# A change to a kernel

A Trainium2 kernel in raw Bass. Each change is traced through the code before it is run; then its result is given, and at the end why.

## The inputs

From the reference program:

~~~python
kernel_name = 'mk_flamingo_gated_d4_seqx_r8_f85d6c'
~~~

The reference program's inputs, by name, type and shape:

~~~text
x: float32 [128, 64, 128]
ctx_1024: float32 [128, 64, 128]
g_xattn: float32 [4]
g_ffn: float32 [4]
L0_xattn_gamma_x: float32 [128]
L0_xattn_beta_x: float32 [128]
L0_xattn_gamma_l: float32 [128]
L0_xattn_beta_l: float32 [128]
L0_xattn_Wq: float32 [128, 512]
L0_xattn_Wkv: float32 [128, 1024]
L0_xattn_Wo: float32 [512, 128]
L0_ffn_gate_w: float32 [8, 128]
L0_ffn_We: float32 [8, 128, 128]
L1_xattn_ln1_g: float32 [128]
L1_xattn_ln1_b: float32 [128]
L1_xattn_ln2_g: float32 [128]
L1_xattn_ln2_b: float32 [128]
L1_xattn_Wq: float32 [128, 128]
L1_xattn_Wk: float32 [128, 128]
L1_xattn_Wv: float32 [128, 128]
L1_xattn_Wfc: float32 [128, 128]
L1_ffn_W_fc: float32 [512, 128]
L1_ffn_W_proj: float32 [128, 512]
L2_xattn_Wk: float32 [128, 128]
L2_xattn_Wv: float32 [128, 128]
L2_xattn_bv: float32 [128]
L2_xattn_Wq: float32 [128, 128]
L2_xattn_bq: float32 [128]
L2_xattn_Wo: float32 [128, 128]
L2_xattn_bo: float32 [128]
L2_ffn_Wr: float32 [128, 8]
L2_ffn_br: float32 [8]
L2_ffn_W1: float32 [8, 128, 192]
L2_ffn_b1: float32 [8, 192]
L2_ffn_W2: float32 [8, 192, 128]
L2_ffn_b2: float32 [8, 128]
L3_xattn_WQ: float32 [128, 128]
L3_xattn_WK: float32 [128, 128]
L3_xattn_WV: float32 [128, 128]
L3_ffn_w_gate: float32 [384, 128]
L3_ffn_w_up: float32 [384, 128]
L3_ffn_w_down: float32 [128, 384]
~~~

## The kernel

This version passes the check below. Parts that the changes do not touch are left out, as marked.

~~~python
from contextlib import ExitStack
import concourse.bass as bass
from concourse import mybir
ALU = mybir.AluOpType
ACT = mybir.ActivationFunctionType
AX = mybir.AxisListType
F32 = mybir.dt.float32
I16 = mybir.dt.int16
U16 = mybir.dt.uint16
U32 = mybir.dt.uint32
P = 128
SEQ = 64
D = 128
PAIR = P // SEQ
EPS = 1e-5
EXPERTS = 8
GROUP = 4
GCOLS = GROUP * P
# ... lines 19 to 37 left out
        self.idx, self.par = idx, par
# ... lines 39 to 43 left out
    def __init__(self, sem, per=1, base=0):
        self.sem, self.per, self.base = sem, per, base
# ... lines 46 to 52 left out
    def at(self, t):
        return self.sems[t.par]
# ... lines 55 to 57 left out
        for sem in self.sems:
# ... lines 59 to 62 left out
class Kit:
    def __init__(self, nc, ctx, args, out):
# ... lines 65 to 69 left out
        self.arena = self.sb("arena", [P, 30720])
        self.taken, self.fronts, self.sems, self.counted = 0, {}, {}, {}
        self.ident = self.konst[:, C_IDENT:C_IDENT + P]
# ... lines 73 to 80 left out
        self.z1T_dram = nc.dram_tensor("z1T_scratch", [self.T, P, P], F32, kind="Internal").ap()
# ... lines 82 to 84 left out
    def sem(self, name):
        return self.ctx.enter_context(self.nc.semaphore(name))
# ... lines 87 to 91 left out
        sem, base = self.shared_sem(name)
# ... lines 93 to 96 left out
    def transfers(self, n, name, per=1):
        (even, base), (odd, _) = (self.shared_sem(name + side) for side in ("_even", "_odd"))
# ... lines 99 to 103 left out
    def take(self, cols):
        a = self.arena[:, self.taken:self.taken + cols]
        self.taken += cols
        assert self.taken <= 30720, self.taken
        return a
# ... lines 109 to 136 left out
def prepare(k):
    nc, a, ps = k.nc, k.a, k.psum
# ... lines 139 to 158 left out
    k.wr2, k.br2 = sb("wr2", [P, EXPERTS]), sb("br2", [P, EXPERTS])
    k.w1s, k.w1tail = sb("w1s", [P, EXPERTS, P]), sb("w1tail", [P, EXPERTS // 2, P])
    k.w2a, k.w2b = sb("w2a", [P, EXPERTS, D]), sb("w2b", [P, EXPERTS // 2, D])
    k.b1c, k.b2r = sb("b1c", [P, CHUNKS2]), sb("b2r", [EXPERTS, D])
# ... lines 163 to 172 left out
    loads = [
        (k.konst[:, :], a["shape_constants"]),
        (gates_raw[:, 0:4], a["g_xattn"].partition_broadcast(P)),
        (gates_raw[:, 4:8], a["g_ffn"].partition_broadcast(P)),
# ... lines 177 to 183 left out
        (k.wr2[:, :], a["L2_ffn_Wr"]), (k.br2[:, :], a["L2_ffn_br"].partition_broadcast(P)),
# ... lines 185 to 209 left out
    loads.append((k.b2r[:, :], a["L2_ffn_b2"]))
# ... lines 211 to 220 left out
    def scalar(act):
# ... lines 222 to 226 left out
        act.activation(k.spike_gate[:, :], k.gates[:, 5:6], ACT.Copy, scale=1.0 / SPIKE_STEPS).then_inc(gates_ready, 1)
        act.wait_ge(turned, 1)
        for dst, src in ((k.wfc1[:, :], ps[:, 0, :]), (k.wpr1[:, :, :].rearrange("p c d -> p (c d)"), ps[:, 1, :]),
                         (woT, ps[:, 2, 0:D]), (k.wg0[:, :], ps[:, 2, 2 * D:2 * D + EXPERTS]),
                         (k.b1c[:, :], ps[:, 2, 3 * D:3 * D + CHUNKS2])):
            act.activation(dst, src, ACT.Copy).then_inc(turned_sb, 1)
        act.wait_ge(gates_ready, 1)
        act.activation(k.B[1][:, :], ps[:, 2, D:2 * D], ACT.Copy, scale=k.gates[:, 3:4]).then_inc(turned_sb, 1)
        act.wait_ge(turned, 2)
        for i, w in enumerate((k.wup3, k.wgt3, k.wdn3)):
            act.activation(w[:, :, :].rearrange("p c d -> p (c d)"), ps[:, 3 + i, 0:3 * D], ACT.Copy).then_inc(turned_sb, 1)
        act.wait_ge(folded, 1)
        act.activation(k.A[0][:, :], ps[:, 6, 0:D], ACT.Copy).then_inc(folded_sb, 1)
        act.activation(k.A[1][:, :], ps[:, 6, D:2 * D], ACT.Copy).then_inc(folded_sb, 1)
        act.activation(k.bqk[:, :], ps[:, 6, 2 * D:2 * D + 1], ACT.Copy).then_inc(folded_sb, 1)
        act.wait_ge(folded, 2)
        act.activation(k.B[0][:, :], ps[:, 7, 0:D], ACT.Copy, scale=k.gates[:, 2:3]).then_inc(folded_sb, 1)
        act.activation(k.bout[:, :], ps[:, 7, D:2 * D], ACT.Copy, scale=k.gates[:, 2:3]).then_inc(folded_sb, 1)
# ... lines 245 to 263 left out
    def tensor(pe):
        all_loaded(pe)
        for c in range(4):
            pe.transpose(ps[:, 0, c * P:(c + 1) * P], fc_raw[:, c * D:(c + 1) * D], k.ident)
            pe.transpose(ps[:, 1, c * P:(c + 1) * P], pr_raw[:, c * P:(c + 1) * P], k.ident)
        pe.transpose(ps[:, 2, 0:D], w2_raw[:, 3 * D:4 * D], k.ident)
        pe.transpose(ps[:, 2, D:2 * D], w3_raw[:, 2 * D:3 * D], k.ident)
# ... lines 271 to 278 left out
        for w in range(3):
            for c in range(3):
                flat = q_deq[:, w].rearrange("p b i -> p (b i)")[:, c * P:(c + 1) * P]
                mm = pe.transpose(ps[:, 3 + w, c * P:(c + 1) * P], flat, k.ident)
# ... lines 283 to 298 left out
def attention0(k, no):
    nc, ps, T = k.nc, k.psum, k.T
# ... lines 301 to 303 left out
    two = lambda n: [k.take(n) for _ in range(2)]
    cin, zh = two(D), two(D)
    Z = [z.rearrange("p (b s i) -> p b s i", b=PAIR, s=2) for z in (k.take(2 * P) for _ in range(3))]
# ... lines 307 to 312 left out
    low, total, rec = (k.take(H0).rearrange("p (o c) -> p o c", o=2) for _ in range(3))
# ... lines 314 to 354 left out
    def tensor(pe):
        k.ready(pe)
        def body(at):
# ... lines 358 to 400 left out
            if t := at(2):
                pe.wait_ge(*f["xhat_ready"](t))
                pe.wait_ge(*s["zhat"](t))
                pe.transpose(ps[:, XT, 2 * P:3 * P], k.xh[:, t.par, :], k.ident)
                pe.transpose(ps[:, XT, 3 * P:4 * P], zh[t.par], k.ident).then_inc(f["xT_psum"].sem, 1)
# ... lines 406 to 410 left out
            if t := at(0):
                for b in range(PAIR):
# ... lines 413 to 419 left out
                    for c in range(HPAIRS):
                        mm = pe.transpose(ps[:, b, c * P:(c + 1) * P], prob[:, b, c * P:(c + 1) * P], k.ident)
# ... lines 422 to 489 left out
    def scalar(act):
# ... lines 491 to 497 left out
        def body(at):
            if t := at(1):
# ... lines 500 to 502 left out
                act.activation(kc, ps[:, 0, :], ACT.Copy).then_inc(s["kc"].sem, 1)
            if t := at(0):
                weights(t, 0)
            if t := at(-1):
                act.wait_ge(*s["av"](t))
                act.activation(oT, ps[:, AV, :], ACT.Copy).then_inc(s["ot_sb"].sem, 1)
            if t := at(0):
                weights(t, 1)
            if t := at(1):
                act.wait_ge(*s["q_psum"](t))
                act.activation(QT.rearrange("p c b i -> p (c b i)"), ps[:, 3, :], ACT.Copy, scale=HD0 ** -0.5)\
                    .then_inc(s["q_sb"].sem, 1)
                act.wait_ge(*s["k_psum"](t))
                act.activation(KT[:, :, 1], ps[:, 1, :].rearrange("p (c b i) -> p c b i", c=HPAIRS, b=PAIR),
                               ACT.Copy).then_inc(s["klat"].sem, 1)
            if t := at(0):
                for n in range(2):
                    act.wait_ge(*s["v_psum"](t, n + 1))
                    act.activation(V[:, n], ps[:, V0 + n, :], ACT.Copy).then_inc(s["v_sb"].sem, 1)
                    act.wait_ge(*s["pt_psum"](t, n + 1))
                    act.activation(probT[:, n].rearrange("p c n -> p (c n)"), ps[:, n, :], ACT.Copy)\
# ... lines 524 to 528 left out
class Route:
    OPS = 2 * GROUP + 3
    def __init__(self, k):
        self.k = k
        self.score = k.take(GROUP * EXPERTS).rearrange("p (j e) -> p j e", j=GROUP)
# ... lines 534 to 536 left out
        self.hit = [k.take(GROUP * EXPERTS).rearrange("p (j e) -> p j e", j=GROUP) for _ in range(2)]
        self.done = k.sig(k.T // GROUP, "routed", self.OPS)
    def run(self, dve, g):
        k, wide = self.k, [P, GROUP, EXPERTS]
        for j in range(GROUP):
            dve.max(self.best[:, j], self.score[:, j]).then_inc(self.done.sem, 1)
        dve.wait_ge(*self.done(g, GROUP))
        k.hold(dve)
        for j in range(GROUP):
            dve.max_index(self.where[:, j], self.best[:, j], self.score[:, j]).then_inc(self.done.sem, 1)
# ... lines 547 to 553 left out
def group_front(k, f, xTg, bank, twice=False):
# ... lines 555 to 581 left out
    def pe_part(pe, g):
# ... lines 583 to 585 left out
        for j in range(GROUP):
            mm = pe.transpose(k.psum[:, bank, j * P:(j + 1) * P], k.xh[:, j, :], k.ident)
        mm.then_inc(f["xT_psum"].sem, 1)
    def act_part(act, g):
        act.wait_ge(*f["xT_psum"](g))
        act.activation(xTg[g.par], k.psum[:, bank, :], ACT.Copy).then_inc(f["xT_sb"].sem, 1)
# ... lines 592 to 596 left out
class Combine:
    def __init__(self, k, f, experts, extra=False):
        self.k, self.f, self.experts, self.extra = k, f, experts, extra
        some = lambda slots, n: [k.take(n) for _ in range(slots)]
        self.scaled, self.pairs = some(2, 4 * D), some(2, 2 * D)
        self.rest, self.half = some(GROUP, D), some(2, D)
        self.s = k.sigs(k.T, dict(y_psum=1, scaled=4, summed=3 if extra else 2, acc=4))
    def scalar(self, act, g, j, coef, bank):
# ... lines 605 to 608 left out
        for i, e in enumerate(self.experts[1]):
            act.activation(self.scaled[t.par][:, i * D:(i + 1) * D], self.k.psum[:, bank, i * D:(i + 1) * D],
                           ACT.Copy, scale=coef[:, j, e:e + 1]).then_inc(s["scaled"].sem, 1)
    def gpsimd(self, pool, g, j, extra=None):
        s, t = self.s, sub(g, j)
        sc, pair, rest = self.scaled[t.par], self.pairs[t.par], self.rest[j]
        pool.wait_ge(*s["scaled"](t))
# ... lines 616 to 623 left out
    def vector(self, dve, g, j, coef, bank):
        s, t = self.s, sub(g, j)
        x, half = self.k.x[:, t.idx, :], self.half[t.par]
        def add(i, into, base):
            e = self.experts[0][i]
            return dve.scalar_tensor_tensor(out=into, in0=self.k.psum[:, bank, i * D:(i + 1) * D],
                                            scalar=coef[:, j, e:e + 1], in1=base, op0=ALU.mult, op1=ALU.add)
# ... lines 631 to 645 left out
def experts0(k, no):
    ps, G = k.psum, k.T // GROUP
# ... lines 648 to 650 left out
    xT = [k.take(GCOLS) for _ in range(LIVE)]
    xs = [v.rearrange("p (e n) -> p e n", e=EXPERTS) for v in (k.take(EXPERTS * GCOLS) for _ in range(2))]
    spread = [v.rearrange("p (j e n) -> p e j n", j=GROUP, e=EXPERTS)
              for v in (k.take(EXPERTS * GCOLS) for _ in range(2))]
# ... lines 655 to 659 left out
    coef = [k.take(GROUP * EXPERTS) for _ in range(2)]
    coefT = [k.take(P) for _ in range(2)]
    shift = k.take(GROUP)
    COLS = GROUP * EXPERTS
    XT, LOGITS, COEFT, OUT = 0, 1, 2, 3
    s = k.sigs(G, dict(shift=1, l_psum=1, l_sb=1, gap=1, share=2, part=1, coef=1, ct_psum=1, ct_sb=1, scaled=EXPERTS,
                       out_psum=1))
    coef_dram = k.nc.dram_tensor("coef0_scratch", [G, COLS, P], F32, kind="Internal").ap()
    coef_stored, coef_spread = k.transfers(G, "coef_stored"), k.transfers(G, "coef_spread")
    d_front, p_front, t_front, _ = group_front(k, f, None, XT)
    wide = [P, GROUP, EXPERTS]
    by_tile = lambda v: v.rearrange("p (j n) -> p j n", j=GROUP)
    def rows_of(g):
        return k.x[:, g.idx * GROUP:(g.idx + 1) * GROUP, :].rearrange("p j n -> p (j n)")
    def sync(sp):
        def body(at):
            if g := at(2):
                sp.wait_ge(*s["ct_sb"](g))
                sp.dma_start(coef_dram[g.idx], coefT[g.par][0:COLS, :]).then_inc(coef_stored.at(g), 16)
                sp.wait_ge(*coef_stored(g))
                if g.has(2):
                    sp.wait_ge(*s["scaled"](g.back(2)))
                sp.dma_start(spread[g.par].rearrange("p e j n -> p j e n"),
                             coef_dram[g.idx].rearrange("(j e) n -> j e n", j=GROUP).partition_broadcast(P))\
# ... lines 684 to 692 left out
    def tensor(pe):
        def outputs(g, j):
            if j == 0 and g.has(2):
                pe.wait_ge(*f["x_updated"](sub(g.back(2), GROUP - 1)))
            for n in range(EXPERTS):
                if j == 0:
                    pe.wait_ge(*s["scaled"](g, n + 1))
# ... lines 700 to 703 left out
        def body(at):
            if g := at(0):
                outputs(g, 0)
            if g := at(3):
# ... lines 708 to 710 left out
                for j in range(GROUP):
                    mm = pe.matmul(ps[:, LOGITS, j * EXPERTS:(j + 1) * EXPERTS], xT[g.idx % LIVE][:, j * P:(j + 1) * P],
                                   k.wg0[:, :], start=True, stop=True)
                mm.then_inc(s["l_psum"].sem, 1)
            if g := at(2):
                pe.wait_ge(*s["coef"](g))
                if g.has(1):
                    pe.wait_ge(*s["ct_sb"](g.back(1)))
                pe.transpose(ps[0:COLS, COEFT, 0:P], coef[g.par], k.ident).then_inc(s["ct_psum"].sem, 1)
# ... lines 720 to 722 left out
            if g := at(4):
# ... lines 724 to 726 left out
                for j in range(GROUP):
                    mm = pe.transpose(ps[:, XT, j * P:(j + 1) * P], k.xh[:, j, :], k.ident)
                mm.then_inc(f["xT_psum"].sem, 1)
        unrolled(G, 4, 0, body)
    def vector(dve):
        def top_two(g):
            dve.wait_ge(*s["l_psum"](g))
            if g.has(1):
                dve.wait_ge(*s["part"](g.back(1)))
            dve.tensor_copy(route.score, ps[:, LOGITS, 0:COLS].rearrange("p (j e) -> p j e", j=GROUP))\
# ... lines 737 to 741 left out
        def coefficients(g):
# ... lines 743 to 747 left out
            if g.has(2):
                dve.wait_ge(*s["ct_psum"](g.back(2)))
            dve.tensor_tensor(coef[g.par].rearrange("p (j e) -> p j e", j=GROUP), part[:, 0], part[:, 1], ALU.add)\
                .then_inc(s["coef"].sem, 1)
        def weigh(g, first, last):
# ... lines 753 to 757 left out
            for n in range(first, last):
                dve.tensor_tensor(by_tile(xs[g.par][:, n]), by_tile(xT[g.idx % LIVE]), spread[g.par][:, n], ALU.mult)\
                    .then_inc(s["scaled"].sem, 1)
        def body(at):
            old, nxt, far, new = at(-1), at(1), at(3), at(4)
# ... lines 763 to 771 left out
            if far:
                top_two(far)
# ... lines 774 to 779 left out
            if nxt:
                weigh(nxt, 0, 3)
            if far:
                coefficients(far)
            if nxt:
                weigh(nxt, 3, EXPERTS)
        unrolled(G, 4, 1, body)
    def scalar(act):
        def body(at):
# ... lines 789 to 794 left out
            if g := at(2):
                act.wait_ge(*s["ct_psum"](g))
                if g.has(2):
                    act.wait_ge(*coef_stored(g.back(2)))
                act.activation(coefT[g.par][0:COLS, :], ps[0:COLS, COEFT, 0:P], ACT.Copy).then_inc(s["ct_sb"].sem, 1)
            if g := at(4):
# ... lines 801 to 807 left out
                if g.has(LIVE):
                    act.wait_ge(*s["scaled"](g.back(LIVE)))
                act.activation(xT[g.idx % LIVE], ps[:, XT, :], ACT.Copy).then_inc(f["xT_sb"].sem, 1)
        unrolled(G, 4, 0, body)
    return dict(sync=sync, gpsimd=gpsimd, tensor=tensor, vector=vector, scalar=scalar)
def attention1(k, no):
    ps, T = k.psum, k.T
# ... lines 815 to 817 left out
    two = lambda n: [k.take(n) for _ in range(2)]
    HALF, ROWS = H1 // 2, 32
# ... lines 820 to 825 left out
    VB = [v.rearrange("p (b n h e) -> p b n h e", b=PAIR, h=2, e=NV)
          for v in (k.take(PAIR * H1 * NV) for _ in range(3))]
# ... lines 828 to 833 left out
    s = k.sigs(T, dict(
        zt=1, k_psum=1, vq_psum=1, k_sb=1, q_sb=1, km=1, vb=2, s_psum=1, smax=2, sshift=2, prob=2, pt_psum=2, pt_sb=2,
        av=1, recip=1, onorm=1, ot_psum=1, ot_sb=1, out_psum=1))
    preset = k.sem("A1_preset")
    PT, S = 2, 3
# ... lines 839 to 859 left out
    def tensor(pe):
        def weights_turned(t, n):
            pe.wait_ge(*s["prob"](t, n + 1))
            for c in range(4):
                mm = pe.transpose(ps[:, PT, c * P:(c + 1) * P],
                                  prob[t.par][:, n, 2 * c:2 * c + 2].rearrange("p h i -> p (h i)"), k.ident)
            mm.then_inc(s["pt_psum"].sem, 1)
        def body(at):
            if t := at(0):
# ... lines 869 to 872 left out
                for b in range(PAIR):
                    for r in range(4):
                        rows = slice(ROWS * r, ROWS * r + ROWS)
                        mm = pe.matmul(ps[64 * b:64 * b + 64, S + r, 0:QUARTER * SEQ],
                                       qT[t.par][rows, b * SEQ:(b + 1) * SEQ],
                                       KM[t.par][rows, b].rearrange("p h i -> p (h i)"), start=True, stop=True)
                mm.then_inc(s["s_psum"].sem, 1)
            if t := at(-2):
# ... lines 881 to 883 left out
                pe.transpose(ps[:, 0, 0:D], on, k.ident).then_inc(s["ot_psum"].sem, 1)
            if t := at(1):
# ... lines 886 to 888 left out
                pe.transpose(ps[:, 7, 3 * D:4 * D], k.xh[:, t.par, :], k.ident).then_inc(f["xT_psum"].sem, 1)
# ... lines 890 to 931 left out
    def vector(dve):
        def scores(n):
            return ps[:, S + 2 * n:S + 2 * n + 2, 0:QUARTER * SEQ].rearrange("p r (h i) -> p r h i", h=QUARTER)
        def maxima(t, n):
            dve.wait_ge(*s["s_psum"](t))
            dve.tensor_reduce(mx[:, n].rearrange("p (r h) -> p r h", r=2), scores(n), AX.X, ALU.max)\
                .then_inc(s["smax"].sem, 1)
        def shift(t, n):
            dve.wait_ge(*s["smax"](t, n + 1))
            dve.tensor_tensor(prob[t.par][:, n].rearrange("p (r h) i -> p r h i", r=2), scores(n),
# ... lines 942 to 979 left out
    def scalar(act):
# ... lines 981 to 985 left out
        def turned(t, n):
            act.wait_ge(*s["pt_psum"](t, n + 1))
            act.activation(probT[:, n], ps[:, PT, :], ACT.Copy).then_inc(s["pt_sb"].sem, 1)
        def body(at):
            if t := at(-2):
                act.wait_ge(*s["ot_psum"](t))
                act.activation(oT, ps[:, 0, 0:D], ACT.Copy).then_inc(s["ot_sb"].sem, 1)
# ... lines 993 to 1002 left out
            if t := at(2):
                act.wait_ge(*s["k_psum"](t))
                act.activation(kT[t.par], ps[:, 1, 3 * D:4 * D], ACT.Copy).then_inc(s["k_sb"].sem, 1)
            if t := at(1):
                act.activation(qT[t.par], ps[:, 1, 0:D], ACT.Copy).then_inc(s["q_sb"].sem, 1)
                for h in range(2):
                    rows = slice(64 * h, 64 * h + 64)
                    act.activation(VB[t.idx % 3][rows, :, :, h, 0:HD1],
                                   ps[rows, 1, D:3 * D].rearrange("p (b n h e) -> p b n h e", b=PAIR, h=2,
                                                                  e=HD1)[:, :, :, h],
                                   ACT.Copy).then_inc(s["vb"].sem, 1)
# ... lines 1014 to 1018 left out
def spike_thresholds():
    import numpy as np
    def count(bits):
        y = np.array([bits], np.int32).view(np.float32)
        mem, fired = np.zeros_like(y), 0
        for _ in range(SPIKE_STEPS):
# ... lines 1025 to 1027 left out
    at = lambda v: int(np.array([v], np.float32).view(np.int32)[0])
# ... lines 1029 to 1036 left out
def spiking1(k, no):
    ps, G = k.psum, k.T // GROUP
# ... lines 1039 to 1041 left out
    xTg = [k.take(GCOLS) for _ in range(2)]
    relu = k.take(NC * GCOLS).rearrange("p (c n) -> p c n", c=NC)
    sq = [v.rearrange("p (c n) -> p c n", c=NC) for v in (k.take(NC * GCOLS) for _ in range(2))]
    count = [k.take(GCOLS) for _ in range(2)]
    edges = spike_thresholds()
    s = k.sigs(G, dict(h_psum=NC, relu=NC, sq=NC, y_psum=1, count=SPIKE_STEPS))
    d_front, p_front, t_front, a_front = group_front(k, f, xTg, 0)
# ... lines 1049 to 1054 left out
    def tensor(pe):
        def body(at):
            if g := at(2):
                t_front(pe, g)
            if g := at(1):
                pe.wait_ge(*f["xT_sb"](g))
                for c in range(NC):
                    if g.has(1):
                        pe.wait_ge(*s["relu"](g.back(1), c + 1))
                    pe.matmul(ps[:, 1 + c, :], k.wfc1[:, c * P:(c + 1) * P], xTg[g.par], start=True, stop=True)\
# ... lines 1065 to 1130 left out
def context_attention(layer):
# ... lines 1132 to 1134 left out
    def stage(k, no):
        ps, G = k.psum, k.T // GROUP
        f = k.front(no)
        f.update(k.sigs(G, dict(xT_psum=1, xT_sb=1)))
        k.stage_memory()
        two = lambda n: [k.take(n) for _ in range(2)]
        by_tile = lambda v: v.rearrange("p (j n) -> p j n", j=GROUP)
        xh, xT, qT, pT = two(GCOLS), two(GCOLS), two(GCOLS), two(GCOLS)
        cT = two(GCOLS)
        VS = D + 1
        vb = [by_tile(k.take(GROUP * VS)) for _ in range(3)]
        prob = [by_tile(v) for v in two(GCOLS)]
        sm, shifted = by_tile(k.take(GROUP * SEQ)), [by_tile(v) for v in two(GROUP * SEQ)]
        xb = two(GCOLS)
        mx, rec = two(GROUP), k.take(GROUP)
        A, B = k.A[layer - 2], k.B[layer - 2]
        XT, Q, S, V, PT, OUT = 0, 1, 2, 3, 4, 5
        HALF = GROUP // 2
        names = dict(q_psum=1, q_sb=1, s_psum=1, smax=1, sshift=1, prob=PAIR, pt_psum=1, pt_sb=1, v_psum=1, v_sb=1,
# ... lines 1154 to 1159 left out
        d_front, p_front, _, _ = group_front(k, f, None, XT)
        def sync(sp):
            def body(at):
                if g := at(4):
# ... lines 1164 to 1166 left out
                    sp.dma_start(by_tile(cT[g.par]), ctxT_dram[g.idx]).then_inc(cT_loaded.at(g), 16)
            unrolled(G, 4, 0, body)
        def gpsimd(pool):
# ... lines 1170 to 1173 left out
            def body(at):
                if g := at(LEAD):
                    p_front(pool, g)
                if biased and (g := at(0)):
# ... lines 1178 to 1180 left out
                    pool.tensor_tensor(by_tile(xb[g.par]), k.x[:, g.idx * GROUP:(g.idx + 1) * GROUP, :],
# ... lines 1182 to 1184 left out
        def tensor(pe):
            pe.wait_ge(preset, 5)
            def body(at):
# ... lines 1188 to 1210 left out
                if g := at(4):
# ... lines 1212 to 1214 left out
                    for j in range(GROUP):
                        mm = pe.transpose(ps[:, XT, j * P:(j + 1) * P], xh[g.par][:, j * D:(j + 1) * D], k.ident)
                    mm.then_inc(f["xT_psum"].sem, 1)
                if g := at(1):
# ... lines 1219 to 1221 left out
                    for j in range(GROUP):
                        mm = pe.transpose(ps[:, PT, j * P:(j + 1) * P], prob[g.par][:, j], k.ident)
# ... lines 1224 to 1235 left out
        def vector(dve):
# ... lines 1237 to 1243 left out
                for j in range(GROUP):
                    if j % HALF == 0:
                        dve.wait_ge(*s["recip"](g, j // HALF + 1))
                        k.hold(dve)
                    x = k.x[:, g.idx * GROUP + j, :]
                    dve.scalar_tensor_tensor(out=x, in0=ps[:, OUT + j // HALF, j % HALF * VS:j % HALF * VS + D],
                                             scalar=rec[:, j:j + 1],
                                             in1=xb[g.par][:, j * D:(j + 1) * D] if biased else x,
                                             op0=ALU.mult, op1=ALU.add).then_inc(f["x_updated"].sem, 1)
            def softmax(g):
                dve.wait_ge(*s["s_psum"](g))
                src = by_tile(ps[:, S, 0:GROUP * SEQ])
                if masked:
                    dve.tensor_tensor(sm, src, k.konst[:, C_CAUSAL:C_CAUSAL + SEQ].unsqueeze(1)
                                      .broadcast_to([P, GROUP, SEQ]), ALU.mult).then_inc(s["masked"].sem, 1)
                    dve.wait_ge(*s["masked"](g))
                    src = sm
                dve.tensor_reduce(mx[g.par], src, AX.X, ALU.max).then_inc(s["smax"].sem, 1)
                dve.wait_ge(*s["smax"](g))
                if g.has(2):
                    dve.wait_ge(*s["prob"](g.back(2)))
                dve.tensor_tensor(shifted[g.par], src, mx[g.par].unsqueeze(2).broadcast_to([P, GROUP, SEQ]),
                                  ALU.subtract).then_inc(s["sshift"].sem, 1)
            def body(at):
                new, now, old = at(LEAD), at(2), at(-1)
                if new:
                    for j in range(GROUP):
                        d_front.stats(dve, new, j)
                    d_front.aggr(dve, new)
                if old:
                    update(old)
                if now:
                    softmax(now)
                if new:
                    if new.has(2):
                        dve.wait_ge(*f["xT_psum"](new.back(2)))
                    for j in range(GROUP):
                        tile_xhat(k, f, dve, sub(new, j), j, out=xh[new.par][:, j * D:(j + 1) * D])
            unrolled(G, LEAD, 1, body)
        def scalar(act):
            act.wait_ge(preset, 5)
            def body(at):
                if g := at(3):
                    act.wait_ge(*s["q_psum"](g))
                    if g.has(2):
                        act.wait_ge(*s["s_psum"](g.back(2)))
                    if biased:
                        act.activation(qT[g.par], ps[:, Q, :], ACT.Identity, bias=k.bqk[:, :])\
                            .then_inc(s["q_sb"].sem, 1)
                    else:
                        act.activation(qT[g.par], ps[:, Q, :], ACT.Copy).then_inc(s["q_sb"].sem, 1)
                if g := at(2):
                    act.wait_ge(*s["v_psum"](g))
                    if g.has(3):
                        act.wait_ge(*s["out_psum"](g.back(3)))
                    act.activation(vb[g.idx % 3][:, :, 0:D], by_tile(ps[:, V, :]), ACT.Copy).then_inc(s["v_sb"].sem, 1)
                if g := at(4):
                    act.wait_ge(*f["xT_psum"](g))
                    if g.has(2):
                        act.wait_ge(*s["q_psum"](g.back(2)))
                    act.activation(xT[g.par], ps[:, XT, :], ACT.Copy).then_inc(f["xT_sb"].sem, 1)
                if g := at(2):
                    act.wait_ge(*s["sshift"](g))
                    if g.has(2):
                        act.wait_ge(*s["pt_psum"](g.back(2)))
                    for b in range(PAIR):
                        rows = slice(64 * b, 64 * b + 64)
                        act.activation(prob[g.par][rows, :, b * SEQ:(b + 1) * SEQ], shifted[g.par][rows], ACT.Exp,
                                       scale=SCALE).then_inc(s["prob"].sem, 1)
                if g := at(1):
                    act.wait_ge(*s["pt_psum"](g))
                    if g.has(2):
                        act.wait_ge(*s["out_psum"](g.back(2)))
                    act.activation(pT[g.par], ps[:, PT, :], ACT.Copy).then_inc(s["pt_sb"].sem, 1)
            unrolled(G, 4, 0, body)
        return dict(sync=sync, gpsimd=gpsimd, tensor=tensor, vector=vector, scalar=scalar)
    return stage
def experts2(k, no):
    ps, G = k.psum, k.T // GROUP
    f = group_signals(k, no)
# ... lines 1324 to 1357 stand in the diff
        def body(at):
            if g := at(3):
                p_front(pool, g)
        steps(pool, G, 3, 0, body)
    def tensor(pe):
        def hidden(g, first):
            for c in range(first, first + 3):
                if c >= NHID:
                    pe.wait_ge(*s["h_sb"](g, c - NHID + 1))
                elif g.has(1):
                    pe.wait_ge(*s["h_sb"](g.back(1), CHUNKS2 - NHID + c + 1))
                w = k.w1s[:, c, 0:P] if c < EXPERTS else k.w1tail[:, c - EXPERTS, :]
                pe.matmul(ps[:, HID + c % NHID, :], w, xTg[g.par], start=True, stop=True).then_inc(s["h_psum"].sem, 1)
        def outputs(g, j):
            if j == 0 and g.has(2):
                pe.wait_ge(*f["x_updated"](sub(g.back(2), GROUP - 1)))
            for c in range(CHUNKS2):
                if j == 0:
                    pe.wait_ge(*s["scaled"](g, c + 1 if c < EXPERTS else EXPERTS + 2 * (c - EXPERTS + 1)))
                w = k.w2a[:, c, :] if c < EXPERTS else k.w2b[:, c - EXPERTS, :]
                mm = pe.matmul(ps[:, OUT + g.par, j * D:(j + 1) * D], hT[g.par][:, c, j * P:(j + 1) * P], w,
# ... lines 1379 to 1384 stand in the diff
                pe.wait_ge(*f["xT_sb"](far))
# ... lines 1386 to 1419 stand in the diff
            dve.wait_ge(*s["smax"](g))
            dve.tensor_tensor(shifted, score, smax.unsqueeze(2).broadcast_to(wide), ALU.subtract)\
                .then_inc(s["shifted"].sem, 1)
        def routing(g):
            dve.wait_ge(*s["expd"](g))
            dve.tensor_reduce(ssum, expd, AX.X, ALU.add).then_inc(s["ssum"].sem, 1)
            dve.wait_ge(*s["ssum"](g))
            dve.reciprocal(srec, ssum).then_inc(s["srec"].sem, 1)
            dve.wait_ge(*s["srec"](g))
            dve.tensor_tensor(route.score, expd, srec.unsqueeze(2).broadcast_to(wide), ALU.mult)\
                .then_inc(s["routing_prob"].sem, 1)
            dve.wait_ge(*s["routing_prob"](g))
            k.hold(dve)
            route.run(dve, g)
            dve.wait_ge(*route.done(g))
            dve.tensor_tensor(hits, route.hit[0], route.hit[1], ALU.add).then_inc(s["hits"].sem, 1)
            dve.wait_ge(*s["hits"](g))
            if g.has(1):
                dve.wait_ge(*s["ct_psum"](g.back(1)))
            dve.scalar_tensor_tensor(out=coef, in0=hits, scalar=k.gates[:, 6:7], in1=route.score,
                                     op0=ALU.mult, op1=ALU.mult).then_inc(s["coef"].sem, 1)
        def weigh(g, first):
            for c in range(first, first + 3):
                dve.wait_ge(*s["h_sb"](g, c + 1))
                if c < EXPERTS:
                    parts = [(slice(0, P), c)]
# ... lines 1446 to 1457 stand in the diff
                dve.tensor_tensor(rows_of(old), ps[:, OUT + old.par, :], rows_of(old), ALU.add)\
                    .then_inc(f["x_updated"].sem, GROUP)
            if new:
# ... lines 1461 to 1466 stand in the diff
            if new:
                for j in range(GROUP):
                    d_front.xhat(dve, new, j)
            if far:
                routing(far)
            if nxt:
                weigh(nxt, 3)
                weigh(nxt, 6)
            if far:
                dve.wait_ge(*s["b2_psum"](far))
                dve.tensor_tensor(rows_of(far), ps[:, LOGITS, :], rows_of(far), ALU.add).then_inc(s["b2_added"].sem, 1)
            if nxt:
                weigh(nxt, 9)
        steps(dve, G, 3, 1, body)
    def scalar(act):
        def hidden_out(g, first):
            for c in range(first, first + 3):
                act.wait_ge(*s["h_psum"](g, c + 1))
                act.activation(hT[g.par][:, c, :], ps[:, HID + c % NHID, :], ACT.Gelu, bias=k.b1c[:, c:c + 1])\
# ... lines 1486 to 1491 stand in the diff
                if far and q == 0:
                    act.wait_ge(*s["shifted"](far))
                    act.activation(expd, shifted, ACT.Exp).then_inc(s["expd"].sem, 1)
                if far and q == 2:
                    act.wait_ge(*s["ct_psum"](far))
# ... lines 1497 to 1503 stand in the diff
    return dict(sync=sync, gpsimd=gpsimd, tensor=tensor, vector=vector, scalar=scalar)
def quantised3(k, no):
    ps, T, G = k.psum, k.T, k.T // GROUP
    f = k.front(no)
    k.stage_memory()
    W = CHUNKS3 * GCOLS
    half = lambda n: k.take(n // 2).bitcast(I16)
    upq = half(G * W).rearrange("p (g n) -> p g n", g=G)
    turned = k.taken
    xdT = k.take(T * P).rearrange("p (g n) -> p g n", g=G)
    mark = k.taken
    xhs = k.take(T * P).rearrange("p (g n) -> p g n", g=G)
    k.taken = mark
    gq, sig, sigq = [half(W) for _ in range(2)], [k.take(W) for _ in range(2)], k.take(W // 2).bitcast(U16)
    gs = [k.take(W) for _ in range(2)]
    gin = [k.take(W)]
    k.taken = turned
    prod = [k.take(W) for _ in range(8)] + [k.arena[:, n * W:(n + 1) * W] for n in range(G - 9)] + [gin[0]]
    gin.append(k.take(W))
    gq2 = [half(W) for _ in range(2)]
    of, oq = [k.arena[:, (G - 9) * W:(G - 8) * W], gin[1]], gq2
    sb = k.sb
    xq, xd = sb("xq", [P, GCOLS], I16), sb("xd", [P, GCOLS])
    affine = sb("affine_of_norm", [P, 2, 2, GROUP])
    xmax, ugmax = sb("xmax", [P, G]), sb("ugmax", [P, 2, G, CHUNKS3])
    gsmax, omax = sb("gsmax", [P, G]), sb("omax", [P, G])
    local, wide = sb("local_max", [P, 2]), sb("wide_max", [2, P])
    top = sb("top_max", [2, 1])
    scale = {n: sb(f"scale_{n}", [P, w]) for n, w in dict(x=1, ug=2, gs=1, o=1).items()}
    inv = {n: sb(f"inv_{n}", [P, w]) for n, w in dict(x=1, ug=2, gs=1, o=1).items()}
    sprod, down = sb("scale_product", [P, 1]), sb("scale_down", [P, 1])
    gs_dram = k.nc.dram_tensor("gated_scratch", [G, P, W], F32, kind="Internal").ap()
    gs_stored, gs_loaded = k.transfers(G, "gated_stored"), k.transfers(G, "gated_loaded")
    s = k.sigs(G, dict(
        shift=2, xhs=GROUP, xmax=1, xq=1, xd=1, t_psum=1, xdT=1, p_psum=2 * CHUNKS3, pmax=2 * CHUNKS3, c_psum=2 * CHUNKS3, upq=CHUNKS3,
        gq=CHUNKS3, sig=1, sigq=1, gs=1, gsmax=1, gq2=1, prod=1, omax=1, oq=1, of=1, y_psum=1))
    SCALES = ("x", "ug", "gs", "o")
    found, spread = k.sem("Q3_scale_found"), k.sem("Q3_scale_spread")
    final = k.sem("Q3_final_scales")
    d_front, p_front, _, _ = group_front(k, f, None, 0)
    def scale_vector(dve, name, columns, factor):
        n, w = SCALES.index(name), scale[name].shape[1]
        dve.tensor_reduce(local[:, 0:w], columns, AX.X, ALU.max).then_inc(found, 1)
        dve.wait_ge(spread, 2 * n + 1)
        dve.tensor_reduce(top[0:w, :], ps[0:w, 7, 0:P], AX.X, ALU.max).then_inc(found, 1)
        dve.wait_ge(found, 5 * n + 2)
        dve.tensor_scalar(wide[0:w, :], k.konst[0:w, C_ONES:C_ONES + P], top[0:w, :], None, ALU.mult)\
            .then_inc(found, 1)
        dve.wait_ge(spread, 2 * n + 2)
        dve.tensor_scalar(scale[name][:, :], ps[:, 7, P:P + w], factor / QMAX_A, 1e-12, ALU.mult, ALU.max)\
            .then_inc(found, 1)
        dve.wait_ge(found, 5 * n + 4)
        dve.reciprocal(inv[name][:, :], scale[name][:, :]).then_inc(found, 1)
        dve.wait_ge(found, 5 * n + 5)
    def scale_tensor(pe, name):
        n, w = SCALES.index(name), scale[name].shape[1]
        pe.wait_ge(found, 5 * n + 1)
        pe.transpose(ps[0:w, 7, 0:P], local[:, 0:w], k.ident).then_inc(spread, 1)
        pe.wait_ge(found, 5 * n + 3)
        pe.matmul(ps[:, 7, P:P + w], wide[0:w, :], k.konst[0:w, C_IDENT:C_IDENT + w], start=True, stop=True)\
            .then_inc(spread, 1)
    def scale_known(eng, name):
        eng.wait_ge(found, 5 * SCALES.index(name) + 5)
    def sync(sp):
        def store(at):
            if g := at(0):
                sp.wait_ge(*s["gs"](g))
                sp.dma_start(gs_dram[g.idx], gs[g.par]).then_inc(gs_stored.at(g), 16)
        steps(sp, G, 0, 0, store)
        def load(at):
            if g := at(0):
                sp.wait_ge(*gs_stored(g))
                if not g.has(1):
                    sp.wait_ge(*s["gs"](g))
                elif not g.has(2):
                    gs_stored.wait_all(sp, G)
                    sp.wait_ge(*s["gsmax"].all(G))
                else:
                    sp.wait_ge(*s["gq2"](g.back(2)))
                sp.dma_start(gin[g.par], gs_dram[g.idx]).then_inc(gs_loaded.at(g), 16)
# ... lines 1584 to 1599 left out
    def tensor(pe):
        scale_tensor(pe, "x")
        def first(at):
# ... lines 1603 to 1607 left out
            if g := at(1):
# ... lines 1609 to 1611 left out
                for j in range(GROUP):
                    mm = pe.transpose(ps[:, 0, j * P:(j + 1) * P], xd[:, j * P:(j + 1) * P], k.ident)
# ... lines 1614 to 1626 left out
        def last(at):
            if g := at(0):
# ... lines 1629 to 1631 left out
                for j in range(GROUP):
                    for c in range(CHUNKS3):
                        mm = pe.matmul(ps[:, g.par, j * P:(j + 1) * P],
                                       of[g.par][:, c * GCOLS + j * P:c * GCOLS + (j + 1) * P], k.wdn3[:, c, :],
# ... lines 1636 to 1728 left out
    def scalar(act):
# ... lines 1730 to 1738 left out
        def first(at):
            if g := at(1):
                act.wait_ge(*s["t_psum"](g))
                k.hold(act)
                act.activation(xdT[:, g.idx, :], ps[:, 0, :], ACT.Copy).then_inc(s["xdT"].sem, 1)
        steps(act, G, 1, 0, first)
        scale_known(act, "ug")
        def second(at):
            if g := at(0):
                for c in range(CHUNKS3):
                    act.wait_ge(*s["c_psum"](g, c + 1))
                    k.hold(act)
                    act.activation(upq[:, g.idx, c * GCOLS:(c + 1) * GCOLS], ps[:, 1 + c, :], ACT.Copy,
# ... lines 1752 to 1754 left out
                for c in range(CHUNKS3):
                    act.wait_ge(*s["c_psum"](g, CHUNKS3 + c + 1))
                    act.activation(gq[g.par][:, c * GCOLS:(c + 1) * GCOLS], ps[:, 1 + CHUNKS3 + c, :], ACT.Copy,
# ... lines 1758 to 1764 left out
        def third(at):
            if g := at(0):
# ... lines 1767 to 1769 left out
                act.activation(gq2[g.par], gin[g.par], ACT.Copy, scale=inv["gs"][:, :])\
# ... lines 1771 to 1773 left out
        def last(at):
            if g := at(0):
                if g.has(2):
                    act.wait_ge(*s["of"](g.back(2)))
                act.activation(oq[g.par], prod[g.idx], ACT.Copy, scale=inv["o"][:, :]).then_inc(s["oq"].sem, 1)
# ... lines 1779 to 1781 left out
def flamingo(nc, args, out, last=8):
    with ExitStack() as ctx:
# ... lines 1784 to 1798 left out
        def _(sp):
# ... lines 1800 to 1808 left out
        def _(pool):
            run(pool, "gpsimd")
        @block.tensor
        def _(pe):
            run(pe, "tensor")
        @block.vector
        def _(dve):
            run(dve, "vector")
        @block.scalar
        def _(act):
            run(act, "scalar")
def shape_constants():
# ... lines 1821 to 1829 left out
    rows = np.arange(P)
    c[:, C_MASK4:C_MASK4 + 8] = (rows[:, None] // HD1) % 4 == np.arange(8)
    c[:, C_CAUSAL:C_CAUSAL + SEQ] = np.arange(SEQ) <= rows[:, None] % SEQ
# ... lines 1833 to 1835 left out
def kernel(**inputs):
# ... lines 1837 to 1842 left out
    for name, a in list(inputs.items()) + [("shape_constants", shape_constants()), ("ctx_turned", turned)]:
        a = np.ascontiguousarray(a)
        arrays[f"in_{name}"] = a
        args[name] = nc.dram_tensor(f"in_{name}", a.shape, mybir.dt.from_np(a.dtype), kind="ExternalInput").ap()
    out = nc.dram_tensor("out_x", inputs["x"].shape, F32, kind="ExternalOutput").ap()
# ... lines 1848 to 1850 left out
~~~

## The check

Each version is built for the chip and then run in the instruction-level simulator with its race detector on. The run must end, and the outputs must be finite and agree with the reference within bounds. A version can fail by a data race, a semaphore race, a deadlock, NaN or inf, wrong values, a read of memory that it has not written, or a refusal by the build. The simulator fills memory that was never written with NaN and refuses most reads of bytes that still belong to an earlier tile.

## Change 1, to the kernel above

~~~diff
--- before.py
+++ after.py
@@ -1324,34 +1324,45 @@
     k.stage_memory()
     xTg = [k.take(GCOLS) for _ in range(2)]
     hT = [v.rearrange("p (c n) -> p c n", c=CHUNKS2) for v in (k.take(CHUNKS2 * GCOLS) for _ in range(2))]
-    wide_coef = [v.rearrange("p (e n) -> p e n", e=EXPERTS) for v in (k.take(EXPERTS * GCOLS) for _ in range(2))]
+    wide_coef = [v.rearrange("p (j e n) -> p e j n", j=GROUP, e=EXPERTS) for v in (k.take(EXPERTS * GCOLS) for _ in range(2))]
     small = lambda: k.take(GROUP * EXPERTS).rearrange("p (j e) -> p j e", j=GROUP)
-    score, shifted, expd, hits, coef = small(), small(), small(), small(), small()
+    score, shifted, expd, hits = small(), small(), small(), small()
+    ROOM = P // GROUP
+    roomy = k.take(P)
+    coef = roomy.rearrange("p (j e) -> p j e", j=GROUP)[:, :, 0:EXPERTS]
+    wr_roomy = k.take(ROOM)
+    b2_blocks = k.take(GCOLS)
+    logitsT = k.take(P)
     route = Route(k)
     smax, ssum, srec = k.take(GROUP), k.take(GROUP), k.take(GROUP)
-    coefT = k.take(GCOLS)
+    coefT = k.take(P)
     HALF = P // 2
     SCALED = 2 * EXPERTS
     XT, LOGITS, COEFT, HID, NHID, OUT = 0, 1, 2, 3, 3, 6
     s = k.sigs(G, dict(
-        l_psum=1, score=1, smax=1, shifted=1, expd=1, ssum=1, srec=1, routing_prob=1, hits=1, coef=1, ct_psum=1,
+        lt_psum=1, lt_sb=1, l_psum=1, score=1, smax=1, shifted=1, expd=1, ssum=1, srec=1, routing_prob=1, hits=1, coef=1, ct_psum=1,
         ct_sb=1, b2_psum=1, b2_added=1, h_psum=CHUNKS2, h_sb=CHUNKS2, scaled=SCALED, out_psum=1))
-    coef_dram = k.nc.dram_tensor("coef_scratch", [G, EXPERTS, GCOLS], F32, kind="Internal").ap()
+    cleared, b2_loaded = k.sem("L2_cleared"), k.sem("L2_biases_loaded")
+    coef_dram = k.nc.dram_tensor("coef_scratch", [G, P, P], F32, kind="Internal").ap()
     coef_stored, coef_spread = k.transfers(G, "coef_stored"), k.transfers(G, "coef_spread")
     d_front, p_front, t_front, a_front = group_front(k, f, xTg, XT)
     wide = [P, GROUP, EXPERTS]
     def rows_of(g):
         return k.x[:, bass.ds(g.idx * GROUP, GROUP), :].rearrange("p j n -> p (j n)")
     def sync(sp):
+        sp.wait_ge(cleared, 4)
+        for j in range(GROUP):
+            sp.dma_start(b2_blocks[j * ROOM:j * ROOM + EXPERTS, j * D:(j + 1) * D], k.a["L2_ffn_b2"])\
+                .then_inc(b2_loaded, 16)
         def body(at):
             if g := at(2):
                 sp.wait_ge(*s["ct_sb"](g))
-                sp.dma_start(coef_dram[g.idx], coefT[0:EXPERTS, :]).then_inc(coef_stored.at(g), 16)
+                sp.dma_start(coef_dram[g.idx], coefT).then_inc(coef_stored.at(g), 16)
                 sp.wait_ge(*coef_stored(g))
                 if g.has(2):
                     sp.wait_ge(*s["scaled"](g.back(2)))
-                sp.dma_start(wide_coef[g.par].rearrange("p e n -> p (e n)"),
-                             coef_dram[g.idx].rearrange("e n -> (e n)").partition_broadcast(P))\
+                sp.dma_start(wide_coef[g.par].rearrange("p e j n -> p j e n"),
+                             coef_dram[g.idx].rearrange("(j e) n -> j e n", j=GROUP)[:, 0:EXPERTS].partition_broadcast(P))\
                     .then_inc(coef_spread.at(g), 16)
         steps(sp, G, 2, 0, body)
     def gpsimd(pool):
@@ -1379,6 +1390,11 @@
                                start=c == 0, stop=c == CHUNKS2 - 1)
             if j == GROUP - 1:
                 mm.then_inc(s["out_psum"].sem, 1)
+        def logits_turned(g):
+            pe.wait_ge(*s["lt_sb"](g))
+            pe.transpose(ps[:, LOGITS, P:2 * P], logitsT, k.ident).then_inc(s["l_psum"].sem, 1)
+        pe.wait_ge(cleared, 4)
+        pe.wait_ge(b2_loaded, 16 * GROUP)
         def body(at):
             g, nxt, far = at(0), at(1), at(2)
             if far:
@@ -1386,34 +1402,39 @@
                 if far.has(1):
                     pe.wait_ge(*s["b2_added"](far.back(1)))
                 for j in range(GROUP):
-                    mm = pe.matmul(ps[:, LOGITS, j * EXPERTS:(j + 1) * EXPERTS], xTg[far.par][:, j * P:(j + 1) * P],
-                                   k.wr2[:, :], start=True, stop=True)
-                mm.then_inc(s["l_psum"].sem, 1)
+                    mm = pe.matmul(ps[j * ROOM:(j + 1) * ROOM, LOGITS, 0:P], wr_roomy, xTg[far.par][:, j * P:(j + 1) * P],
+                                   start=True, stop=True)
+                mm.then_inc(s["lt_psum"].sem, 1)
+                if not nxt:
+                    logits_turned(far)
             for q in range(GROUP):
                 if nxt:
                     hidden(nxt, 3 * q)
+                if far and nxt and q == 0:
+                    logits_turned(far)
                 if g:
                     outputs(g, q)
                 if far and q == 1:
                     pe.wait_ge(*s["coef"](far))
                     if far.has(1):
                         pe.wait_ge(*s["ct_sb"](far.back(1)))
-                    for j in range(GROUP):
-                        mm = pe.transpose(ps[0:EXPERTS, COEFT, j * P:(j + 1) * P], coef[:, j], k.ident)
-                    mm.then_inc(s["ct_psum"].sem, 1)
+                    pe.transpose(ps[:, COEFT, 0:P], roomy, k.ident).then_inc(s["ct_psum"].sem, 1)
                 if far and q == 2:
                     pe.wait_ge(*s["ct_sb"](far))
-                    for j in range(GROUP):
-                        mm = pe.matmul(ps[:, LOGITS, j * D:(j + 1) * D], coefT[0:EXPERTS, j * P:(j + 1) * P],
-                                       k.b2r[:, :], start=True, stop=True)
-                    mm.then_inc(s["b2_psum"].sem, 1)
+                    pe.matmul(ps[:, LOGITS, :], coefT, b2_blocks, start=True, stop=True).then_inc(s["b2_psum"].sem, 1)
             if at(3):
                 t_front(pe, at(3))
         steps(pe, G, 3, 0, body)
     def vector(dve):
+        dve.memset(roomy, 0.0).then_inc(cleared, 1)
+        dve.memset(b2_blocks, 0.0).then_inc(cleared, 1)
+        dve.memset(wr_roomy, 0.0).then_inc(cleared, 1)
+        dve.wait_ge(cleared, 3)
+        dve.tensor_copy(wr_roomy[:, 0:EXPERTS], k.wr2[:, :]).then_inc(cleared, 1)
+        dve.wait_ge(cleared, 4)
         def scores(g):
             dve.wait_ge(*s["l_psum"](g))
-            dve.tensor_tensor(score, ps[:, LOGITS, 0:GROUP * EXPERTS].rearrange("p (j e) -> p j e", j=GROUP),
+            dve.tensor_tensor(score, ps[:, LOGITS, P:2 * P].rearrange("p (j e) -> p j e", j=GROUP)[:, :, 0:EXPERTS],
                               k.br2[:, :].unsqueeze(1).broadcast_to(wide), ALU.add).then_inc(s["score"].sem, 1)
             dve.wait_ge(*s["score"](g))
             dve.tensor_reduce(smax, score, AX.X, ALU.max).then_inc(s["smax"].sem, 1)
@@ -1446,12 +1467,10 @@
                 else:
                     parts = [(slice(h * HALF, h * HALF + HALF), 2 * (c - EXPERTS) + h) for h in range(2)]
                 for rows, e in parts:
-                    dve.tensor_tensor(hT[g.par][rows, c, :], hT[g.par][rows, c, :], wide_coef[g.par][rows, e, :],
-                                      ALU.mult).then_inc(s["scaled"].sem, 1)
+                    by_tile = hT[g.par][rows, c, :].rearrange("p (j n) -> p j n", j=GROUP)
+                    dve.tensor_tensor(by_tile, by_tile, wide_coef[g.par][rows, e], ALU.mult).then_inc(s["scaled"].sem, 1)
         def body(at):
             old, nxt, far, new = at(-1), at(1), at(2), at(3)
-            if far:
-                scores(far)
             if old:
                 dve.wait_ge(*s["out_psum"](old))
                 dve.wait_ge(*s["b2_added"](old))
@@ -1461,6 +1480,8 @@
                 for j in range(GROUP):
                     d_front.stats(dve, new, j)
                 d_front.aggr(dve, new)
+            if far:
+                scores(far)
             if nxt:
                 dve.wait_ge(*coef_spread(nxt))
                 weigh(nxt, 0)
@@ -1486,6 +1507,9 @@
                     .then_inc(s["h_sb"].sem, 1)
         def body(at):
             nxt, far = at(1), at(2)
+            if far:
+                act.wait_ge(*s["lt_psum"](far))
+                act.activation(logitsT, ps[:, LOGITS, 0:P], ACT.Copy).then_inc(s["lt_sb"].sem, 1)
             for q in range(GROUP):
                 if nxt:
                     hidden_out(nxt, 3 * q)
@@ -1497,7 +1521,7 @@
                     if far.has(1):
                         act.wait_ge(*coef_stored(far.back(1)))
                         act.wait_ge(*s["b2_psum"](far.back(1)))
-                    act.activation(coefT[0:EXPERTS, :], ps[0:EXPERTS, COEFT, :], ACT.Copy).then_inc(s["ct_sb"].sem, 1)
+                    act.activation(coefT, ps[:, COEFT, 0:P], ACT.Copy).then_inc(s["ct_sb"].sem, 1)
             if at(3):
                 a_front(act, at(3))
         steps(act, G, 3, 0, body)
~~~

### Trace

1. Hunks in order.
   - `wide_coef` becomes a `p e j n` view over `(j e n)` memory.
   - `coef` becomes a strided view of the new `roomy`. `wr_roomy`, `b2_blocks` and `logitsT` are new, and `coefT` shrinks to P columns.
   - Signals `lt_psum`, `lt_sb` and semaphores `cleared`, `b2_loaded` are new. `coef_dram` becomes `[G, P, P]`.
   - SP gets four bias DMAs, a full `coefT` store and a sliced broadcast load.
   - PE writes logits transposed into four quadrants of bank 1, turns them back through `logits_turned`, makes one coefficient transpose and one bias matmul.
   - DVE gets three memsets and a copy, reads scores from columns P:2P, multiplies by a 3-D view, and runs `scores(far)` after the update and stats.
   - ACT copies `logitsT` at the start of a trip and copies the whole `coefT`.

2. Shapes of the logits. With ROOM = 32, `ps[j * ROOM:(j + 1) * ROOM, LOGITS, 0:P]` takes stationary `wr_roomy` [128, 32] and moving [128, 128]. The output is 32 by 128, starting at partitions 0, 32, 64 and 96. The Trainium skill's TensorE page gives those starts as the column tiles and says matmuls complete in program order, so the increment on j = 3 covers all four. Row 32j+e, column n holds logit e of token n in tile j. Transposing puts that at row n, column 32j+e, and `scores` reads `[:, :, 0:EXPERTS]` of the 32-wide blocks. The index agrees.

3. Could the flags of these writes spoil each other in bank 1? The four matmuls are complete groups with `start=True`, in separate quadrants. The later transpose at columns P:2P may clear bits over the bank, but the skill's PSUM page says bits are cleared, not data. Nothing in this bank accumulates across instructions, so no value is lost.

4. Bank 1 between engines. PE writes 0:P and increments `lt_psum`; ACT waits, reads and increments `lt_sb`; PE waits in `pe.wait_ge(*s["lt_sb"](g))` before writing P:2P. DVE waits `l_psum`, reads, and leads through `coef`, `ct_psum` and `ct_sb` to the bias matmul, which PE issues only after `pe.wait_ge(*s["ct_sb"](far))`. DVE's read of the sum gives `b2_added`, on which PE waits before the next group's logits. Each hand-over in the bank is a wait on a completion.

5. `logitsT` reuse: ACT writes it for group 1 after `lt_psum(1)`. PE reached that matmul only after `b2_added(0)`, which lies behind `l_psum(0)`, the completion of the reading transpose. Closed by that chain.

6. New operands before first read. `roomy`, `b2_blocks` and `wr_roomy` are memset whole, raising `cleared` to 3; DVE waits 3, copies `wr2` into columns 0:8, reaching 4. SP waits 4 before the DMAs over `b2_blocks`; PE waits 4 and `16 * GROUP` = 64, the full sum of four DMAs, so no partial count can pass. `logitsT` is written on all 128 partitions, because the four quadrants cover bank rows 0 to 127. Unused rows and columns are zeros, not unwritten bytes. `k.wr2` is now read by DVE; its load stands on the same line of the list as `k.br2`, which DVE already reads. The wait for the loads is left out.

7. Do the memsets meet arena bytes that the previous stage still uses? They stand at the top of `vector`, before `steps`. The lines that separate stages (`run`, `stage_memory`) are left out, so no printed line shows a conflict. This place remains the least visible.

8. Coefficients. `coef` is columns 32j to 32j+7 of `roomy`; only those are rewritten, after `dve.wait_ge(*s["ct_psum"](g.back(1)))`. The transpose gives row 32j+e, column token. `coefT` is copied from ps partitions 0:128, columns 0:128, a match for its new size. ACT keeps the waits on `coef_stored` and `b2_psum` of the previous group, so both readers of `coefT` are done. PE keeps `ct_sb(far.back(1))` before reusing bank 2.

9. The bias matmul: sum over 32j+e of `coefT` times `b2_blocks`. Row 32j+e is nonzero only in columns jD to (j+1)D, so output column jD+d for token n is the sum over e of coef[j,e] b2[e,d]. The output is 512 fp32, one bank. Same sum as before.

10. Broadcast. `coef_dram[g]` splits 128 rows into j = 4, e = 32, cut to 8, giving [128, 4, 8, 128] after the broadcast. The destination rearranged to `p j e n` is contiguous in that order. In `weigh`, `wide_coef[rows, e]` is [rows, 4, 128] and `by_tile` has the same shape; `rows` is equal on both inputs, so they start in the same quadrant. Counts: 8 single parts plus 4 times 2 is 16 = SCALED. The wait on `scaled(g.back(2))` before overwriting stays.

11. Can the new waits form a cycle? First trip with far = 0: no nxt, so PE issues the logits, then `logits_turned` at once; ACT answers at its trip start, DVE scores, ACT exponentiates at q = 0, and PE waits `coef` at q = 1. Middle trip, g = 3, nxt = 4, far = 5: ACT waits `lt_psum(5)`, for which PE needs `xT_sb(5)` and `b2_added(4)` from the trip before. PE then issues `hidden(4, 0)`, whose waits name group 3's `h_sb`, also from the trip before, and `logits_turned(5)`. DVE first updates group 2, whose `out_psum` came at the end of PE's previous trip, then stats, then scores. ACT does `hidden_out(4, 0)` before waiting `shifted(5)`; DVE needs `l_psum(5)` only. `weigh(4, 0)` needs the first three `h_sb`, already produced. PE's q = 1 wait on `coef(5)` follows `hidden(4, 3)`, whose waits are those same three. In the last trips far is absent and PE, ACT and DVE all skip their new parts together. No cycle appears.

12. Moving `scores` behind the update: `update(old)` touches group 2's rows and banks 6 or 7; scores touches bank 1 and small tiles. Order among them carries no data. Growth in the arena is +128+32+512+128-32-384 = 384 columns over two 6144-column `hT`, two 4096-column `wide_coef` and about 2,300 of others, roughly 22,800 of 30,720 if the stage starts at zero.

13. Weighing: no fault is found in the printed lines. The riskiest new access is the four-quadrant logits write with ACT's copy and the return transpose in the same bank, closed by `pe.wait_ge(*s["lt_sb"](g))`. The residual risk is the stage-start memsets and the builder's view of the quadrant outputs. The forecast is a pass.

Verdict before the run: it passes the check (chance of passing: 77 in 100).

### Result

The version passed the check. It also gave the right result on a Trainium2 chip.

## Why change 1 passed

A near version failed with a data race:

~~~text
RaceCondition: Single-core race (core 0)
WRITE(arena) without proper synchronization with prior op WRITE(arena) which is DVE instruction #3070, but this WRITE is only synchronized with DVE instructions through #3067.
Prior Instruction I-22435 : DVE Memset out=[dt.float32@arena_set+21760:[[30720, 128], [1, 32]]] mode=Const constant=0 
Current Instruction I-22436 : DVE TensorCopy out=[dt.float32@arena_set+21760:[[30720, 128], [1, 8]]] in=[dt.float32@wr2_set:[[8, 128], [1, 8]]]  update:S[L2_cleared]++1
~~~

From that version to this one:

~~~diff
--- before.py
+++ after.py
@@ -1351,5 +1351,5 @@
         return k.x[:, bass.ds(g.idx * GROUP, GROUP), :].rearrange("p j n -> p (j n)")
     def sync(sp):
-        sp.wait_ge(cleared, 3)
+        sp.wait_ge(cleared, 4)
         for j in range(GROUP):
             sp.dma_start(b2_blocks[j * ROOM:j * ROOM + EXPERTS, j * D:(j + 1) * D], k.a["L2_ffn_b2"])\
@@ -1394,5 +1394,5 @@
             pe.wait_ge(*s["lt_sb"](g))
             pe.transpose(ps[:, LOGITS, P:2 * P], logitsT, k.ident).then_inc(s["l_psum"].sem, 1)
-        pe.wait_ge(cleared, 3)
+        pe.wait_ge(cleared, 4)
         pe.wait_ge(b2_loaded, 16 * GROUP)
         def body(at):
@@ -1429,7 +1429,8 @@
         dve.memset(roomy, 0.0).then_inc(cleared, 1)
         dve.memset(b2_blocks, 0.0).then_inc(cleared, 1)
-        dve.memset(wr_roomy, 0.0)
+        dve.memset(wr_roomy, 0.0).then_inc(cleared, 1)
+        dve.wait_ge(cleared, 3)
         dve.tensor_copy(wr_roomy[:, 0:EXPERTS], k.wr2[:, :]).then_inc(cleared, 1)
-        dve.wait_ge(cleared, 3)
+        dve.wait_ge(cleared, 4)
         def scores(g):
             dve.wait_ge(*s["l_psum"](g))
~~~

The easiest place to break is the new clearing code at the top of `vector`. `dve.memset(wr_roomy, 0.0)` writes all 32 columns, and `dve.tensor_copy(wr_roomy[:, 0:EXPERTS], k.wr2[:, :])` writes the first 8 again on the same engine. The passing version makes the memset increment `cleared` and puts `dve.wait_ge(cleared, 3)` before the copy, so all three memsets have completed first.

The near version gave this memset no increment and placed its wait for 3 after the copy. Its message names exactly that pair: Memset over `[1, 32]`, then TensorCopy over `[1, 8]`, both at `arena` offset 21760. The copy was synchronized only through DVE instruction #3067, while the memset was #3070.

The rule, that program order on DVE does not order two overlapping writes for the checker, comes from the message. The Trainium skill's VectorE page states the related read-after-write hazard, not this write after write.

With the fourth increment, the waits of SP and PE become 4, which covers the copy. PE also waits `b2_loaded` at 64. Bank 1 is passed on by `lt_psum`, `lt_sb`, `l_psum`, the chain `coef`, `ct_psum`, `ct_sb`, then `b2_psum` and `b2_added`. The near version was not shown on a chip; the passing one was right on it.

The trace in hindsight. The forecast was right. Step 6 came nearest: it records "DVE waits 3, copies `wr2` into columns 0:8, reaching 4", but uses it only to show that bytes are written, and never asks whether the memset and the copy overlap on one engine. Step 13 ranks bank 1 as riskiest instead. Steps 6 and 7 rested partly on left-out lines, the wait for the loads and the stage boundary; the pass settles both for the simulator. Step 12's condition is borne out: 1024 + 12288 + 8192 + 128 + 128 = 21760, the message's offset for `wr_roomy`, so the stage starts at arena column zero. The quadrant outputs doubted in step 13 were accepted by the build and right on the chip.

To carry over. When a change clears a buffer and then writes part of it on the same Vector queue, check that a wait for a count that covers the clear, or an explicit drain, stands before the second write, and where increments are added, that the other engines' counts are raised to match.
